# A change to a kernel

A Trainium2 kernel in raw Bass. Each change is traced through the code before it is run; then its result is given, and at the end why.

## The inputs

From the reference program:

~~~python
kernel_name = 'mk_adj_ffn_d1_adj_r2_02df37'
~~~

The reference program's inputs, by name, type and shape:

~~~text
x: float32 [128, 128, 256]
adj: float32 [128, 128, 128]
L0_gnn_Wv: float32 [256, 256]
L0_gnn_bv: float32 [256]
L0_gnn_aw: float32 [512, 1]
L0_gnn_ab: float32 [1]
L0_gnn_Wk: float32 [3, 256, 256]
L0_gnn_bk: float32 [3, 256]
L0_ffn_switch_w: float32 [16, 256]
L0_ffn_switch_b: float32 [16]
L0_ffn_expert_w: float32 [16, 256, 256]
L0_ffn_expert_b: float32 [16, 256]
~~~

## The kernel

This version passes the check below. Parts that the changes do not touch are left out, as marked.

~~~python
from contextlib import ExitStack
import concourse.bass as bass
from concourse import mybir
P = 128
ALU = mybir.AluOpType
ACT = mybir.ActivationFunctionType
F32 = mybir.dt.float32
F32R = mybir.dt.float32r
BF16 = mybir.dt.bfloat16
U32 = mybir.dt.uint32
I32 = mybir.dt.int32
AX_X = mybir.AxisListType.X
EPS = 1e-5
ROW_EPS = 1e-12
SLOPE = 0.2
CAPACITY_FACTOR = 1.2
BODY = 16
# ... lines 18 to 22 left out
LAG_ROUTE = 7
LAG_OUT = 10
LEAD_STATS = 7
LEAD_X0 = 2
LEAD_XT = 1
# ... lines 28 to 30 left out
def graph_then_experts(nc, x, adj, WvT, bv, aw, ab, Wk, bk, swT, sb_, ewT, eb, out):
    B, N, D = x.shape
    KT = D // P
    E = swT.shape[1]
    TOK = B * N
# ... lines 36 to 39 left out
    TILE_U = E * P
    ROW = D + 4
    NMR, RSTD, PROB, TOKEN = D, D + 1, D + 2, D + 3
    NV = 4
# ... lines 44 to 50 stand in the diff
    STEPPED = (NG - FIRST_STEP) * G
    LASTS = 2 * E - 1
    NT = STEPPED + LASTS
    assert N == P and Wk.shape[0] == 3 and B % BODY == 0 and G == 4
    rowbuf = nc.dram_tensor("rowbuf", [ROWS, ROW], F32, kind="Internal").ap()
    parts = nc.dram_tensor("parts", [2, E, D], F32R, kind="Internal").ap()
    with ExitStack() as ctx:
        def sb(name, shape, dt=F32):
            return ctx.enter_context(nc.sbuf_tensor(name, shape, dt))
        def psum(name):
            return ctx.enter_context(nc.psum_tensor(name, [P, 512], F32))
        def sem(name):
            return ctx.enter_context(nc.semaphore(name))
        ps_z0 = [psum("ps_z0a"), psum("ps_z0b")]
        ps_z12 = [psum("ps_z12a"), psum("ps_z12b")]
        ps_xt = psum("ps_xt")
        ps_t = psum("ps_t")
        ps_lg = [psum("ps_lga"), psum("ps_lgb")]
        ps_set = ps_lg[1]
        ps_log, ps_tile = ps_lg
        ps_bx = [*ps_z12, ps_tile]
        ps_by = ps_z0
        ident = sb("ident", [P, P])
# ... lines 74 to 80 stand in the diff
        lent = sb("lent", [P, RY, D])
        wvt = lent[:, 4:4 + KT, :]
        awt = sb("awt", [P, 2, KT])
        bvt = sb("bvt", [P, KT])
        bvb = lent[:, 6, :].rearrange("p (t m) -> p t m", t=KT)
        abt = sb("abt", [P, 1])
        first = sb("first", [P, G])
        cvec = sb("cvec", [P, NV])
        csum = sb("csum", [P, 2])
        cjs = sb("cjs", [P, 2])
# ... lines 91 to 94 left out
        w0r = lent_w[:].rearrange("p (t d) -> p t d", t=KT)
        w0h = sb("w0h", [P, KT, W0C], F32R)
        w0l = sb("w0l", [P, KT, W0C], F32R)
        lent_b = sb("lent_b", [P, 3 * D])
        bkr = lent_b[:].rearrange("p (k d) -> p k d", k=3)
        bias = sb("bias", [P, D])
        hb = sb("hb", [P, 2, D])
# ... lines 102 to 109 stand in the diff
        ain = sb("ain", [P, BODY, N])
        rows = sb("rows", [P, BODY, ROW])
        rin = sb("rin", [P, RI, ROW])
# ... lines 113 to 119 left out
        x0 = sb("x0", [P, RB, D])
        xth = sb("xth", [P, RB, D], F32R)
        xtl = sb("xtl", [P, RB, D], F32R)
# ... lines 123 to 180 left out
        d_v = sem("d_v")
        d_w12 = sem("d_w12")
        d_pair0 = sem("d_pair0")
# ... lines 184 to 189 stand in the diff
        s_w12l = sem("s_w12l")
        s_w0l = sem("s_w0l")
        s_bias = sem("s_bias")
        s_hb = sem("s_hb")
# ... lines 194 to 200 stand in the diff
        d_fill = sem("d_fill")
        d_scat = [sem(f"d_scat{q}") for q in range(NB)]
        d_out = [sem(f"d_out{q}") for q in range(2)]
        s_fill = sem("s_fill")
        s_passed = sem("s_passed")
        s_pc = sem("s_pc")
        s_vc = sem("s_vc")
        s_wh = sem("s_wh")
        s_pe0 = sem("s_pe0")
# ... lines 210 to 247 left out
        s_oh = sem("s_oh")
        s_pre = sem("s_pre")
        s_pos = sem("s_pos")
# ... lines 251 to 256 stand in the diff
        s_pick = sem("s_pick")
        s_tab = sem("s_tab")
        d_row = [sem(f"d_row{r}") for r in range(RI)]
# ... lines 260 to 263 left out
        b_y = sem("b_y")
# ... lines 265 to 268 left out
        def phase_a(eng, slot_fn, first, last):
            def run(it, lo, hi):
                for k in range(lo, hi):
                    slot_fn(it, k)
# ... lines 273 to 283 left out
        def bat(it, rel):
            return it * NB + rel // G
        def xr(i):
            return 2 + i % 2 if i < WOVEN else i % RB
        def before_in(i):
            return max((j for j in range(max(0, i - RB), i) if xr(j) == xr(i)), default=-1)
        def step_of(i):
            return min(i // G, STEPPED // G) + 1
        def woven(it, k):
            i = it * BODY + k - FIRST_STEP * G - LAG_TILE
            return i if 0 <= i < WOVEN else None
        IT, G30, G31 = PASSES - 1, BODY - 2 * G, BODY - G
        OUT_LEFT = B - LAG_OUT + 1
        fill = rin[:, RI - 1, :]
        ewh_f = ewh[:].rearrange("p e t f -> p (e t f)")
        ewl_f = ewl[:].rearrange("p e t f -> p (e t f)")
        ewr_f = ewr[:].rearrange("p e t f -> p (e t f)")
        EW = KT * D
        def piece_at(it, k):
            m = it * BODY + k - 1
# ... lines 304 to 309 stand in the diff
        def _(sp):
            xd = x.rearrange("(c g) n d -> c n g d", g=G)
            ad = adj.rearrange("(c g) n m -> c n g m", g=G)
            outd = out.rearrange("(c g) n d -> c n g d", g=G)
            def load(c, q):
                sp.dma_start(xin[:, q * G:(q + 1) * G, :], xd[c]).then_inc(d_x[q], 16)
                sp.dma_start(ain[:, q * G:(q + 1) * G, :], ad[c]).then_inc(d_a[q], 16)
            def load_expert(e):
# ... lines 318 to 323 stand in the diff
            sp.dma_start(awt[:], aw.rearrange("p (h t) -> p h t", h=2)).then_inc(d_v, 16)
            sp.dma_start(bvt[:], bv).then_inc(d_v, 16)
            sp.dma_start(abt[:], ab.rearrange("(a o) -> a o", a=1).to_broadcast([P, 1])).then_inc(d_v, 16)
            sp.dma_start(xin[:, G:2 * G, :], xd[1]).then_inc(d_x[1], 16)
            sp.dma_start(ain[:, 0:G, :], ad[0]).then_inc(d_a[0], 16)
            sp.dma_start(swb[:], sb_.rearrange("(a o) -> a o", a=1).to_broadcast([P, E])).then_inc(d_r, 16)
            sp.dma_start(sw[:], swT.rearrange("(t p) e -> p t e", p=P)).then_inc(d_r, 16)
            sp.dma_start(ain[:, G:2 * G, :], ad[1]).then_inc(d_a[1], 16)
            sp.dma_start(bkr, bk.rearrange("(a k) d -> a k d", a=1).to_broadcast([P, 3, D])).then_inc(d_bk, 16)
            sp.dma_start(ebr[:], eb).then_inc(d_eb, 16)
# ... lines 334 to 336 left out
            load_expert(1)
            def load_biases():
                sp.wait_ge(s_eb, 2)
# ... lines 340 to 348 stand in the diff
                sp.dma_start(outd[c], od[:, par * G:(par + 1) * G, :]).then_inc(d_out[par], 16)
            def load_tiles(i, m):
                _, firsts = nc.values_load_multi_w_load_instructions(
                    tab_row[0:1, i:i + m], [mybir.EngineType.SP], min_val=0, max_val=TOP)
                for i, first in zip(range(i, i + m), firsts):
                    if i >= RI:
                        sp.wait_ge(b_fin, i - RI + 1)
                    sp.dma_start(rin[:, i % RI, :], rowbuf[bass.ds(first, P, E), :]).then_inc(d_row[i % RI], 16)
            def load_step(c):
                sp.wait_ge(d_scat[c % NB], 16 * G * (c // NB + 1))
                if c == FIRST_STEP:
                    sp.wait_ge(d_fill, 16)
                if c >= FIRST_STEP:
                    sp.wait_ge(s_tab, c - FIRST_STEP + 1)
                    load_tiles((c - FIRST_STEP) * G, G)
            for c in range(NG + 1):
# ... lines 365 to 370 left out
                if c + NB < NG:
                    sp.wait_ge(s_x1, (c + 1) * G)
# ... lines 373 to 380 left out
            load_step(NG - 1)
            store(NG - 1)
            sp.wait_ge(s_tab, NG - FIRST_STEP + 1)
            for i in range(STEPPED, NT, G):
                load_tiles(i, min(G, NT - i))
            for par in range(2):
                sp.wait_ge(d_out[par], 16 * (B // G // 2))
            for r in range(RY):
                sp.wait_ge(b_sc[r], 16 * len(range(r, NT, RY)))
        @block.gpsimd
        def _(pool):
            pool.memset(fill, 0.0).then_inc(s_pc, 1)
            pool.wait_ge(s_pc, 1)
            pool.memset(rin[:, RI - 1, TOKEN:ROW], NOWHERE).then_inc(s_fill, 1)
            pool.memset(onesf[:], 1.0).then_inc(s_pc, 1)
            pool.memset(steps_bf[:], float(E)).then_inc(s_pc, 1)
# ... lines 397 to 405 stand in the diff
                               base=0, channel_multiplier=-1).then_inc(s_pc, 1)
            pool.iota(rev[:], pattern=[[0, G], [-1, E]], base=E, channel_multiplier=0,
                      allow_small_or_imprecise_dtypes=True).then_inc(s_pc, 1)
            pool.iota(pos[:, 1, G * E:(G + 1) * E], pattern=[[1, E]], base=0, channel_multiplier=0,
                      allow_small_or_imprecise_dtypes=True).then_inc(s_pc, 1)
            pool.iota(rows[:, 0:G, TOKEN], pattern=[[P, G]], base=0, channel_multiplier=1,
                      allow_small_or_imprecise_dtypes=True).then_inc(s_tok, 1)
            def slot_fn(it, k):
                g = k + LEAD_X0
                if valid(it, g):
                    q = g // G % 2
                    if it * BODY + g == 0:
                        pool.wait_ge(s_ve0, 1)
                        pool.tensor_tensor(r1[:, 0, 0:2], ve1[:, 0, 0:2], mhalf[:, 0:2], ALU.pow).then_inc(s_r0, 1)
                        pool.wait_ge(s_r0, 1)
                    elif it * BODY + g == 2:
                        pool.wait_ge(s_ve1, 1)
                        pool.tensor_tensor(r1[:, 0, 2:G], ve1[:, 0, 2:G], mhalf[:, 2:G], ALU.pow).then_inc(s_r1, 1)
                        pool.wait_ge(s_r1, 1)
                    elif g % G == 0:
                        pool.wait_ge(s_ve1, bat(it, g) + 1)
                        pool.tensor_tensor(r1[:, q, :], ve1[:, q, :], mhalf[:], ALU.pow).then_inc(s_r1, 1)
                        pool.wait_ge(s_r1, bat(it, g) + 1)
                    ge(pool, s_x0t, it * BODY + g - 1)
# ... lines 430 to 440 stand in the diff
                    row_factors(it, g)
                g = k - LAG_OUT
                if valid(it, g):
                    if it * BODY + g == 0:
# ... lines 445 to 452 stand in the diff
                pool.tensor_tensor(rows[:, r:r + G, RSTD], ve2[:, g // G % 2, :], mhalf[:],
# ... lines 454 to 460 stand in the diff
                    rp = (r - G) % BODY
                    pool.tensor_scalar(rows[:, r:r + G, TOKEN], rows[:, rp:rp + G, TOKEN],
                                       float(G * P), None, ALU.add).then_inc(s_tok, 1)
                pool.wait_ge(s_tok, bat(it, g) + 1)
                alone(pool)
            def row_scatter(it, g):
                r = g % BODY
                i = g // G % 2 * G + g % G
                pool.indirect_dma_start(
                    out=rowbuf, out_offset=bass.IndirectOffsetOnAxis(ap=idx[:, i:i + 1], axis=0),
                    in_=rows[:, r, :], in_offset=None, bounds_check=last_row, oob_is_err=False,
                ).then_inc(d_scat[r // G], 16)
            def scatter(i):
                c = min(i // G + FIRST_STEP, NG - 1)
                if i % G == 0 and i <= STEPPED - G:
                    if i == 0:
                        for b in range(c):
                            pool.wait_ge(d_out[b % 2], 16 * (b // 2 + 1))
                    pool.wait_ge(d_out[c % 2], 16 * (c // 2 + 1))
                pool.wait_ge(b_fin, i + 1)
                pool.indirect_dma_start(
                    out=out.rearrange("g n d -> (g n) d"),
                    out_offset=bass.IndirectOffsetOnAxis(ap=tok[:, i % RY:i % RY + 1], axis=0),
                    in_=yo[:, i % RY, :], in_offset=None, bounds_check=top_row, oob_is_err=False,
                ).then_inc(b_sc[i % RY], 16)
            pool.tensor_tensor(first[:], onesf[:, 0:G], mhalf[:], ALU.pow)
# ... lines 487 to 498 left out
            pool.memset(step_u[:], 0.0).then_inc(s_tk, 1)
            pool.wait_ge(s_tk, 9)
            pool.iota(step_u[:, :, E - 1], pattern=[[TILE_U, LASTS]], base=TILE_U, channel_multiplier=0,
# ... lines 502 to 520 stand in the diff
            w12d = [Wk[2].rearrange("(t p) d -> p t d", p=P), Wk[1].rearrange("(t p) d -> p t d", p=P)]
            for h in range(2):
                act.dma_start(w12r[:, :, h * D:(h + 1) * D], w12d[h]).then_inc(d_w12, 16)
            act.wait_ge(s_pc, 2)
            act.activation(e1[:, 0, 0:1], onesf[:, 0:1], ACT.Exp)
            act.dma_start(w0r[:, :, 0:D], Wk[0].rearrange("(t p) d -> p t d", p=P)).then_inc(d_w0, 16)
            def slot_fn(it, k):
                g = k + LEAD_XT
                gx = k - LAG_XFT
                if it == 0 and k == FILL_AT:
                    act.wait_ge(s_fill, 1)
                    act.dma_start(rowbuf[0:E * P].rearrange("(p o) r -> p o r", o=E),
                                  fill.rearrange("p (o r) -> p o r", o=1).to_broadcast([P, E, ROW])).then_inc(d_fill, 16)
                if valid(it, g):
                    act.wait_ge(s_x0t, it * BODY + g + 1)
                    act.copy(xth[:, g % 2, :], ps_xt[:, 0:D]).then_inc(s_x0h, 1)
# ... lines 537 to 539 left out
                if valid(it, g):
                    act.wait_ge(s_tt, it * BODY + g + 1)
                    act.copy(tt[:, g % 2, :], ps_t[:, P:2 * P]).then_inc(s_tte, 1)
# ... lines 543 to 545 left out
                if valid(it, g):
                    act.wait_ge(s_tz2, it * BODY + g + 1)
                    act.copy(z1[:, g % 2, :], ps_z12[g % 2][:, D:2 * D]).then_inc(s_z1, 1)
# ... lines 549 to 552 left out
                if valid(it, g):
                    act.wait_ge(s_st, it * BODY + g + 1)
                    ge(act, s_em, it * BODY + g - 1)
                    act.activation(e1[:, g % 2, :], ps_t[:, 0:P], ACT.Exp, bias=svs[:, g % 2, 1:2])
                    act.activation(e2[:, g % 2, :], ps_t[:, 0:P], ACT.Exp, bias=svs[:, g % 2, 2:3],
                                   scale=SLOPE).then_inc(s_e, 1)
                    act.wait_ge(s_z12, it * BODY + g + 1)
                    act.copy(z2[:, g % 2, :], ps_z12[g % 2][:, 0:D]).then_inc(s_z2, 1)
# ... lines 561 to 564 left out
                if g % G == 0 and valid(it, g):
                    q = g // G % 2
                    act.wait_ge(s_mv1, it * BODY + g + G)
                    act.mul(nm1[:, q, :], mv1[:, q * G:(q + 1) * G, 0], -1.0)
                    act.add(ve1[:, q, :], mv1[:, q * G:(q + 1) * G, 1], EPS).then_inc(s_ve1, 1)
                g = k - LAG_ROUTE
                if g % G == 0 and valid(it, g):
# ... lines 572 to 579 stand in the diff
            def turned_rows(it, g):
                act.wait_ge(s_xft, it * BODY + g + 1)
                act.copy(xft[:], ps_xt[:, D:2 * D]).then_inc(s_xfe, 1)
            def default_rows(it, g):
                b2 = g // G % 2
                j = g % G
                if j == 0:
                    act.wait_ge(s_slot, bat(it, g) + 1)
                    ge(act, d_out[b2], 16 * (bat(it, g) // 2))
                act.activation(od[:, b2 * G + j, :], rows[:, g % BODY, 0:D], ACT.Identity,
                               bias=oc[:, b2, j:j + 1], scale=oa[:, b2, j:j + 1]).then_inc(s_odw, 1)
            def row_moments(it, g):
# ... lines 592 to 594 left out
                act.add(ve2[:, q, :], mv2[:, q * G:(q + 1) * G, 1], EPS).then_inc(s_ve2, 1)
            def exponentials(it, g):
                act.wait_ge(s_df, bat(it, g) + 1)
                act.activation(ex[:], df[:], ACT.Exp).then_inc(s_ex, 1)
            def norm(i):
                act.wait_ge(d_row[i % RI], 16 * (i // RI + 1))
# ... lines 601 to 607 stand in the diff
                src = ps_tile if i < WOVEN else ps_bx[i % 3]
                act.copy(xth[:, xr(i), :], src[:, 0:D]).then_inc(b_hi, 1)
            def tile(i):
                if i + 1 < NT:
                    high(i + 1)
                if i + 3 < NT:
                    norm(i + 3)
            def first_moments(lo, signal):
                act.wait_ge(s_mv1, lo + 2)
                act.mul(nm1[:, 0, lo:lo + 2], mv1[:, lo:lo + 2, 0], -1.0)
                act.add(ve1[:, 0, lo:lo + 2], mv1[:, lo:lo + 2, 1], EPS).then_inc(signal, 1)
            first_moments(0, s_ve0)
            act.wait_ge(d_w12, 32)
            for kt in range(KT):
                act.copy(w12h[:, kt, :], w12r[:, kt, :]).then_inc(s_wh, 1)
            slot_fn(0, -LEAD_XT)
            first_moments(2, s_ve1)
            phase_a(act, slot_fn, 0, 1)
            turned_rows(IT, BODY - 2)
            norm(WOVEN)
            norm(WOVEN + 1)
            turned_rows(IT, BODY - 1)
            row_moments(IT, G31)
            high(WOVEN)
            default_rows(IT, OUT_LEFT - IT * BODY)
# ... lines 633 to 657 stand in the diff
                    dve.wait_ge(s_wh, kt + 1)
                    dve.tensor_tensor(w12l[:, kt, :], w12r[:, kt, :], w12h[:, kt, :].bitcast(F32),
                                      ALU.subtract).then_inc(s_w12l, 1)
            def attention_columns():
# ... lines 662 to 674 stand in the diff
                dve.tensor_tensor(bias[:], bkr[:, 0, :], bkr[:, 1, :], ALU.add).then_inc(s_bias, 1)
                dve.wait_ge(s_bias, 1)
                dve.tensor_tensor(bias[:], bias[:], bkr[:, 2, :], ALU.add).then_inc(s_bias, 1)
            def expert_biases(it, k):
# ... lines 679 to 681 left out
                if isinstance(it, int) and it == 0 and k == 1:
                    dve.wait_ge(s_eb, 1)
                    dve.tensor_tensor(ebl[:], ebr[:], ebh[:].bitcast(F32), ALU.subtract).then_inc(s_eb, 1)
            def slot_fn(it, k):
                def n(rel):
                    return it * BODY + rel + 1
                def step(lag):
                    c, rest = divmod(it * BODY + k - lag, G)
                    return c if rest == 0 and FIRST_STEP <= c < NG - 1 else None
                counts, chooses = step(LAG_ROUTE + 3), step(LAG_ROUTE + 4)
# ... lines 692 to 714 left out
                if valid(it, g):
# ... lines 716 to 718 left out
                    dve.tensor_tensor(xtl[:, g % 2, :], ps_xt[:, 0:D], xth[:, g % 2, :].bitcast(F32),
                                      ALU.subtract).then_inc(s_x0l, 1)
# ... lines 721 to 744 left out
                if valid(it, g):
                    dve.wait_ge(s_z0, n(g))
                    dve.tensor_tensor(svs[:, g % 2, :], ps_z0[g % 2][:, D:W0C], cvec[:], ALU.add).then_inc(s_sv, 1)
# ... lines 748 to 779 left out
                if counts is not None:
                    rises(counts)
                i = woven(it, k)
                if i is not None:
                    low(i)
# ... lines 785 to 791 stand in the diff
                if routes:
                    first_candidate(it, gr)
                g = k
# ... lines 795 to 802 left out
                if valid(it, g):
# ... lines 804 to 806 left out
                    dve.tensor_tensor_reduce(al[:, c, :], ain[:, g % BODY, :], em[:, c, :], 1.0, ROW_EPS,
                                             ALU.mult, ALU.add, rs[:, c:c + 1]).then_inc(s_al, 1)
# ... lines 809 to 815 left out
                if valid(it, g):
                    dve.wait_ge(s_ri, n(g))
                    dve.tensor_scalar(tm[:, c, :], al[:, c, :], ri[:, c:c + 1], None, ALU.mult).then_inc(s_tm, 1)
# ... lines 819 to 831 left out
            def biased_sum(it, g):
# ... lines 833 to 836 left out
                dve.tensor_tensor(hb[:, g % 2, :], ps_z0[g % 2][:, 0:D], bias[:], ALU.add).then_inc(s_hb, 1)
            def residual(it, g):
# ... lines 839 to 842 left out
                dve.wait_ge(s_hb, it * BODY + g + 1)
                dve.scalar_tensor_tensor(rows[:, r, 0:D], hb[:, g % 2, :], 0.0, xin[:, r, :], ALU.max,
                                         ALU.add).then_inc(s_x1, 1)
# ... lines 846 to 857 left out
            def centred():
                dve.wait_ge(s_sws, 1)
                dve.scalar_tensor_tensor(
                    swc[:], ps_log[:, 2 * G * E:2 * G * E + E].rearrange("p (o e) -> p o e", o=1)
                    .to_broadcast([P, KT, E]), -1.0 / D, sw[:], ALU.mult, ALU.add).then_inc(s_swc, 1)
            def scaled_logits(it, g):
# ... lines 864 to 867 left out
                dve.tensor_tensor(lg[:], per_expert(ps_log[:, g // G % 2 * G * E:(g // G % 2 + 1) * G * E]),
                                  over_experts(rows[:, r:r + G, RSTD]), ALU.mult).then_inc(s_lgr, 1)
            def add_bias(it, g):
# ... lines 871 to 874 left out
                dve.tensor_tensor(lg[:], lg[:], swb[:].rearrange("p (o e) -> p o e", o=1).to_broadcast([P, G, E]),
                                  ALU.add).then_inc(s_lgb, 1)
            def top_logit(it, g):
                dve.wait_ge(s_lgb, bat(it, g) + 1)
                dve.tensor_reduce(mx[:], lg[:], AX_X, ALU.max).then_inc(s_ro, 1)
            def differences(it, g):
                dve.wait_ge(s_ro, bat(it, g) * NRO + 1)
                dve.tensor_tensor(df[:], lg[:], over_experts(mx[:]), ALU.subtract).then_inc(s_df, 1)
            def candidates(it, g):
                dve.wait_ge(s_df, bat(it, g) + 1)
                dve.scalar_tensor_tensor(wr[:], df[:], 0.0, rev[:], ALU.is_equal, ALU.mult).then_inc(s_ro, 1)
            def first_candidate(it, g):
                dve.wait_ge(s_ro, bat(it, g) * NRO + 2)
# ... lines 888 to 962 left out
            def starts(c):
                after(c, 3)
                dve.tensor_tensor(start[:, 0:E], done[:], upto[:, 0:E], ALU.subtract).then_inc(s_pick, 1)
# ... lines 966 to 968 left out
            def rises(c):
                after(c, 4)
                dve.tensor_tensor(rise[:], start[:, 0:E], start[:, 1:1 + E], ALU.subtract).then_inc(s_pick, 1)
            def steps(c):
                after(c, 6)
                dve.tensor_tensor(pick[:, 0:G, :], step_u[:, 0:G, :], by_expert(rise[:], G),
                                  ALU.add).then_inc(s_pick, 1)
            def picked(c):
                after(c, 7)
                dve.tensor_tensor(pick[:, 0:G, :], pick[:, 0:G, :], past[:, 0:G, :], ALU.mult).then_inc(s_pick, 1)
            def tile_rows(c):
                after(c, 8)
                i = (c - FIRST_STEP) * G
                with nc.allow_low_precision(reason="whole numbers, summed in float32 and below 2**24"):
                    dve.tensor_reduce(tab_row[:, i:i + G], pick[:, 0:G, :], AX_X, ALU.add).then_inc(s_pick, 1)
# ... lines 984 to 991 left out
            def limits(c):
                dve.tensor_tensor(have[:], full[:, 1:1 + E], done[:], ALU.add).then_inc(s_pick, 1)
# ... lines 994 to 1010 left out
            def last_tiles(turn):
                def link(n, ins):
                    ins.then_inc(s_pick, 1)
                    after(NG, n)
# ... lines 1015 to 1042 left out
            def low(i):
                dve.wait_ge(b_hi, i + 1)
                src = ps_tile if i < WOVEN else ps_bx[i % 3]
                dve.tensor_tensor(xtl[:, xr(i), :], src[:, 0:D], xth[:, xr(i), :].bitcast(F32),
                                  ALU.subtract).then_inc(b_lo, 1)
            def finish(i):
                c, r = i % RY, i % RI
                src = ps_tile[:, D:2 * D] if i < WOVEN else ps_by[i % 2][:, 0:D]
                dve.wait_ge(b_y, i + 1)
                ge(dve, b_sc[c], 16 * (i // RY))
                if i < STEPPED:
                    dve.tensor_copy(tok[:, c:c + 1], rin[:, r, TOKEN:ROW])
                else:
                    dve.tensor_tensor(tok[:, c:c + 1], rin[:, r, TOKEN:ROW], mask[:, i - STEPPED:i - STEPPED + 1],
                                      ALU.max)
                dve.scalar_tensor_tensor(yo[:, c, :], src, rin[:, r, PROB:PROB + 1],
                                         rin[:, r, 0:D], ALU.mult, ALU.add).then_inc(b_fin, 1)
            def tile(i):
# ... lines 1061 to 1076 stand in the diff
            c = NG - 2
            norm_field(IT, G30)
            dropped(IT, G30)
            default_factors(IT, G30)
            row_of_token(IT, G30)
# ... lines 1082 to 1086 left out
            finish(WOVEN - 1)
# ... lines 1088 to 1090 left out
            low(WOVEN)
            starts(c)
            passed(c)
            scaled_logits(IT, G31)
            rises(c)
            add_bias(IT, G31)
            steps(c)
            top_logit(IT, G31)
            picked(c)
            differences(IT, G31)
            tile_rows(c)
            candidates(IT, G31)
            tile_experts(c)
            first_candidate(IT, G31)
            reached(c)
# ... lines 1106 to 1114 stand in the diff
            own_rows(IT, G31)
            norm_field(IT, G31)
            dropped(IT, G31)
            default_factors(IT, G31)
            row_of_token(IT, G31)
            finish(WOVEN + 1)
            last_step(NG - 1)
            for i in range(WOVEN + 2, NT):
                tile(i)
                if i < WOVEN + 8:
                    last_tiles(i - WOVEN - 2)
        @block.tensor
        def _(pe):
            def fillers(n, bank):
                for _ in range(n):
                    pe.matmul(bank[:, 0:P], ident[:], ident[:], start=True, stop=True, skip_group_check=True)
            def product(psum_out, part, lhs_h, lhs_l, rhs_h, rhs_l, start=False, stop=False):
                return pe.matmul(psum_out, lhs_l if part == 2 else lhs_h, rhs_l if part == 1 else rhs_h,
                                 start=start, stop=stop, skip_group_check=True)
            PARTS = [(part, t) for part in range(3) for t in range(KT)]
            def slot_fn(it, k):
# ... lines 1136 to 1138 left out
                def times_w(psum_out, w_h, w_l, steps, stop):
                    for part, t in steps:
                        ts = slice(t * P, (t + 1) * P)
                        mm = product(psum_out, part, xth[:, c, ts], xtl[:, c, ts], w_h[:, t, :], w_l[:, t, :],
                                     start=(part == 0 and t == 0), stop=stop and (part, t) == PARTS[-1])
                    return mm
                gx = k - LAG_XFT
                g = k + LEAD_XT
# ... lines 1147 to 1152 left out
                if valid(it, g):
                    pe.wait_ge(s_x0, n(g))
                    for t in range(KT):
# ... lines 1156 to 1162 stand in the diff
                if it * BODY + k == -LEAD_XT:
                    c = 0
                    times_w(ps_z12[0][:], w12h, w12l, PARTS[:3], False)
                if valid(it, k) and it * BODY + k > 0:
                    if valid(it, k - 2):
                        pe.wait_ge(s_z1, n(k - 2))
                    times_w(ps_z12[c][:], w12h, w12l, PARTS[:3], False)
                g = k - 1
                d = g % 2
                if valid(it, g):
                    pe.wait_ge(s_tm, n(g))
                    gr = k - LAG_ROUTE - 2
                    if gr % G == 0 and valid(it, gr):
                        pe.wait_ge(s_pos, bat(it, gr) + 1)
                    pe.transpose(ps_t[:, P:2 * P], tm[:, d, :], ident[:]).then_inc(s_tt, 1)
                if valid(it, k):
                    if valid(it, k - 2):
                        pe.wait_ge(s_hb, n(k - 2))
                    if it * BODY + k == 0:
                        pe.wait_ge(s_w0l, 1)
                    times_w(ps_z0[c][:, 0:W0C], w0h, w0l, PARTS, True).then_inc(s_z0, 1)
                if valid(it, g):
                    pe.wait_ge(s_tte, n(g))
                    pe.wait_ge(s_z2, n(g))
                    pe.matmul(ps_z12[d][:, D:2 * D], tt[:, d, :], z2[:, d, :], start=False, stop=True,
                              skip_group_check=True).then_inc(s_tz2, 1)
# ... lines 1189 to 1194 left out
                if valid(it, k):
# ... lines 1196 to 1199 left out
                    pe.transpose(ps_t[:, 0:P], svs[:, c, 0:1].to_broadcast([P, P]), ident[:]).then_inc(s_st, 1)
                    times_w(ps_z12[c][:], w12h, w12l, PARTS[4:], True).then_inc(s_z12, 1)
                if valid(it, gx):
                    logits(it, gx)
                if valid(it, g):
                    pe.wait_ge(s_z1, n(g))
                    pe.matmul(ps_z0[d][:, 0:D], tt[:, d, :], z1[:, d, :], start=False, stop=True,
                              skip_group_check=True).then_inc(s_tz1, 1)
                if it * BODY + k == 1:
                    pe.wait_ge(d_r, 32)
                    for t in range(KT):
                        mm = pe.matmul(ps_log[:, 2 * G * E:2 * G * E + E], onesf[:], sw[:, t, :],
                                       start=(t == 0), stop=(t == KT - 1))
                    mm.then_inc(s_sws, 1)
# ... lines 1214 to 1218 left out
            def turned_rows(it, g):
                ge(pe, s_xfe, it * BODY + g)
                pe.wait_ge(s_x1, it * BODY + g + 1)
                for t in range(KT):
                    mm = pe.transpose(ps_xt[:, D + t * P:D + (t + 1) * P], rows[:, g % BODY, t * P:(t + 1) * P],
                                      ident[:])
                mm.then_inc(s_xft, 1)
            def logits(it, g):
# ... lines 1227 to 1233 left out
                for t in range(KT):
                    mm = pe.matmul(ps_log[:, (b2 * G + j) * E:(b2 * G + j + 1) * E], xft[:, t * P:(t + 1) * P],
                                   swc[:, t, :], start=(t == 0), stop=(t == KT - 1), skip_group_check=True)
                if j == G - 1:
                    mm.then_inc(s_log, 1)
            def counts(it, g, alone_in_bank):
                pe.wait_ge(s_oh, bat(it, g) + 1)
                if alone_in_bank:
                    pe.wait_ge(s_pos, bat(it, g))
                ohf = oh[:, g // G % 2].rearrange("p g e -> p (g e)")
                o = 2 * P
                for sh in range(1, G + 1):
                    pe.matmul(ps_t[:, o + sh * E:o + (G + 1) * E], steps_bf[:], ohf[:, 0:(G + 1 - sh) * E],
                              start=(sh == 1), stop=False, skip_group_check=True)
                pe.matmul(ps_t[:, o:o + G * E], before_bf[:], ohf, start=False, stop=True,
                          skip_group_check=True).then_inc(s_pre, 1)
            def turn(i):
# ... lines 1251 to 1254 left out
                if i == WOVEN:
                    pe.wait_ge(s_z1, B)
                if WOVEN <= i < WOVEN + 3 and i % 3 == 2:
                    pe.wait_ge(b_fin, WOVEN)
                pe.wait_ge(b_xf, i + 1)
                dst = ps_tile if i < WOVEN else ps_bx[i % 3]
                for t in range(KT):
                    mm = pe.transpose(dst[:, t * P:(t + 1) * P], x0[:, xr(i), t * P:(t + 1) * P], ident[:])
                mm.then_inc(b_xt, 1)
            at = {}
            def experts_of(i, m):
                pe.wait_ge(s_tab, step_of(i))
                _, at_i = nc.values_load_multi_w_load_instructions(
                    tab_exp[0:1, i:i + m], [mybir.EngineType.PE], min_val=0, max_val=E - 1,
                    skip_runtime_bounds_check_because="VectorE makes each entry by an AND with E - 1")
                for j in range(m):
# ... lines 1271 to 1277 stand in the diff
                if i >= WOVEN + 2:
                    pe.wait_ge(b_fin, i - 1)
                if i < WOVEN and i % G == 0:
                    experts_of(i, G)
                e = at.pop(i)
                pe.wait_ge(b_lo, i + 1)
                y = ps_tile[:, D:2 * D] if i < WOVEN else ps_by[i % 2][:, 0:D]
                c = xr(i)
# ... lines 1286 to 1327 stand in the diff
    import numpy as np
    import concourse.bacc as bacc
    from concourse import mybir
    from concourse.bass_utils import run_bass_kernel_spmd
    ins = {
# ... lines 1333 to 1335 left out
        "ewT": np.transpose(L0_ffn_expert_w, (0, 2, 1)), "eb": L0_ffn_expert_b,
# ... lines 1337 to 1347 left out
~~~

## The check

Each version is built for the chip and then run in the instruction-level simulator with its race detector on. The run must end, and the outputs must be finite and agree with the reference within bounds. A version can fail by a data race, a semaphore race, a deadlock, NaN or inf, wrong values, a read of memory that it has not written, or a refusal by the build. The simulator fills memory that was never written with NaN and refuses most reads of bytes that still belong to an earlier tile.

## Change 1, to the kernel above

~~~diff
--- before.py
+++ after.py
@@ -44,7 +44,7 @@
     W0C = D + NV
     PASSES = B // BODY
     RB, RI, RY = 4, 8, 8
-    EPP = 2
+    EPP = 3
     NB = BODY // G
     NG = B // G
     WOVEN = B + 1 - FIRST_STEP * G - LAG_TILE
@@ -74,7 +74,6 @@
         onesf = sb("onesf", [P, P])
         steps_bf = sb("steps_bf", [P, P], BF16)
         before_bf = sb("before_bf", [P, P], BF16)
-        two_ones = sb("two_ones", [P, P], F32R)
         rev = sb("rev", [P, G, E])
         swb = sb("swb", [P, E])
         sw = sb("sw", [P, KT, E])
@@ -102,8 +101,8 @@
         ebr = sb("ebr", [E, D])
         ebh = sb("ebh", [E, D], F32R)
         ebl = sb("ebl", [E, D], F32R)
-        ebp = sb("ebp", [P, E * D], F32R)
         ewr = sb("ewr", [P, EPP, KT, D])
+        ewb = sb("ewb", [P, EPP, D])
         ewh = sb("ewh", [P, E, KT, D], F32R)
         ewl = sb("ewl", [P, E, KT, D], F32R)
         xin = sb("xin", [P, BODY, D])
@@ -184,6 +183,7 @@
         s_id = sem("s_id")
         s_ve0 = sem("s_ve0")
         s_r0 = sem("s_r0")
+        s_pe1 = sem("s_pe1")
         d_w0 = sem("d_w0")
         d_bk = sem("d_bk")
         d_r = sem("d_r")
@@ -194,7 +194,6 @@
         d_eb = sem("d_eb")
         d_ebp = sem("d_ebp")
         s_eb = sem("s_eb")
-        s_ebz = sem("s_ebz")
         d_ew = [sem(f"d_ew{q}") for q in range(EPP)]
         d_x = [sem(f"d_x{q}") for q in range(NB)]
         d_a = [sem(f"d_a{q}") for q in range(NB)]
@@ -251,6 +250,7 @@
         s_slot = sem("s_slot")
         s_tok = sem("s_tok")
         s_odw = sem("s_odw")
+        s_ewd = sem("s_ewd")
         s_ewh = sem("s_ewh")
         s_ewl = sem("s_ewl")
         s_tk = sem("s_tk")
@@ -304,6 +304,8 @@
             return m if 0 <= m < E * KT else None
         def piece(w, m):
             return w[:, m * D:(m + 1) * D]
+        def span(m):
+            return slice(0, P - m % KT)
         def staged(m):
             return ewr_f[:, m % (EPP * KT) * D:(m % (EPP * KT) + 1) * D]
         @block.sync
@@ -318,6 +320,7 @@
                 if e >= EPP:
                     sp.wait_ge(s_ewl, (e - EPP + 1) * KT)
                 sp.dma_start(ewr[:, e % EPP], ewT[e].rearrange("(t p) f -> p t f", p=P)).then_inc(d_ew[e % EPP], 16)
+                sp.dma_start(ewb[:, e % EPP], ewT[e, D - 1:D, :].to_broadcast([P, D])).then_inc(d_ew[e % EPP], 16)
             sp.dma_start(xin[:, 0:2, :], xd[0][:, 0:2, :]).then_inc(d_pair0, 16)
             sp.dma_start(xin[:, 2:G, :], xd[0][:, 2:G, :]).then_inc(d_x[0], 16)
             sp.dma_start(wvt, WvT.rearrange("(t p) d -> p t d", p=P)).then_inc(d_v, 16)
@@ -340,9 +343,8 @@
                 sp.dma_start(parts[0].bitcast(F32), ebh[:].bitcast(F32)).then_inc(d_ebp, 16)
                 sp.dma_start(parts[1].bitcast(F32), ebl[:].bitcast(F32)).then_inc(d_ebp, 16)
                 sp.wait_ge(d_ebp, 32)
-                sp.wait_ge(s_ebz, 2)
-                sp.dma_start(ebp[0:2, :].bitcast(F32),
-                             parts.rearrange("r e d -> r (e d)").bitcast(F32)).then_inc(d_ebp, 16)
+                sp.dma_start(ewh[P - 1:P, :, KT - 1, :].bitcast(F32), parts[0:1].bitcast(F32)).then_inc(d_ebp, 16)
+                sp.dma_start(ewl[P - 1:P, :, KT - 1, :].bitcast(F32), parts[1:2].bitcast(F32)).then_inc(d_ebp, 16)
             def store(c):
                 sp.wait_ge(s_odw, (c + 1) * G)
                 par = c % 2
@@ -397,9 +399,8 @@
             pool.memset(mhalf[:], -0.5).then_inc(s_pc, 1)
             pool.memset(cvec[:], 0.0).then_inc(s_pc, 1)
             pool.memset(w0r[:, :, D:W0C], 0.0).then_inc(s_pc, 1)
-            pool.memset(two_ones[:].bitcast(F32), 0.0).then_inc(s_pc, 1)
-            pool.wait_ge(s_pc, 7)
-            pool.memset(two_ones[0:2, :].bitcast(F32), 1.0).then_inc(s_pc, 1)
+            pool.wait_ge(s_pc, 6)
+            pool.memset(x0[:, 2:RB, D - 1:D], 1.0).then_inc(s_pc, 1)
             pool.affine_select(ident[:], onesf[:], pattern=[[1, P]], compare_op=ALU.is_equal, fill=0.0,
                                base=0, channel_multiplier=-1).then_inc(s_id, 1)
             pool.affine_select(before_bf[:], steps_bf[:], pattern=[[1, P]], compare_op=ALU.is_gt, fill=0.0,
@@ -430,11 +431,16 @@
                     alone(pool)
                     pool.tensor_scalar(x0[:, g % 2, :], xin[:, g % BODY, :], nm1[:, q, g % G:g % G + 1],
                                        r1[:, q, g % G:g % G + 1], ALU.add, ALU.mult).then_inc(s_x0, 1)
-                if it * BODY + k in (4, 5):
-                    half = (it * BODY + k - 4) * E * D // 2
-                    pool.memset(ebp[:, half:half + E * D // 2].bitcast(F32), 0.0).then_inc(s_ebz, 1)
+                m = piece_at(it, k + 1)
+                if m is not None:
+                    e = m // KT
+                    if m % KT == 0:
+                        pool.wait_ge(d_ew[e % EPP], 32 * (e // EPP + 1))
+                    pool.tensor_tensor(staged(m)[span(m)], staged(m)[span(m)], ewb[span(m), e % EPP, :],
+                                       ALU.subtract).then_inc(s_ewd, 1)
+                rows_first = it * BODY + k >= B - 1
                 i = woven(it, k - 1)
-                if i is not None:
+                if i is not None and not rows_first:
                     scatter(i)
                 g = k - LAG_X1 - G
                 if g % G == 0 and valid(it, g):
@@ -445,8 +451,11 @@
                         pool.wait_ge(d_fill, 16)
                         alone(pool)
                     if g % G == 0:
+                        pool.wait_ge(s_slot, bat(it, g) + 1)
                         tokens(it, g)
                     row_scatter(it, g)
+                if i is not None and rows_first:
+                    scatter(i)
             def row_factors(it, g):
                 r = g % BODY
                 pool.wait_ge(s_ve2, bat(it, g) + 1)
@@ -454,7 +463,6 @@
                                    ALU.pow).then_inc(s_r2, 1)
             def tokens(it, g):
                 r = g % BODY
-                pool.wait_ge(s_slot, bat(it, g) + 1)
                 if bat(it, g) > 0:
                     pool.wait_ge(s_tok, bat(it, g))
                     alone(pool)
@@ -502,19 +510,24 @@
                       allow_small_or_imprecise_dtypes=True).then_inc(s_tk, 1)
             last_row = pool.to_reg(ROWS - 1)
             top_row = pool.to_reg(TOK - 1)
-            pool.wait_ge(s_pc, 11)
+            pool.wait_ge(s_pc, 10)
             phase_a(pool, slot_fn, -LEAD_X0, 1)
             for g in range(OUT_LEFT - IT * BODY, G30):
                 row_scatter(IT, g)
             tokens(IT, G30)
+            pool.wait_ge(s_slot, NG - 1)
             row_scatter(IT, G30)
+            row_scatter(IT, G30 + 1)
             row_factors(IT, G31)
-            for g in range(G30 + 1, G31):
-                row_scatter(IT, g)
+            row_scatter(IT, G30 + 2)
+            row_scatter(IT, G30 + 3)
+            scatter(WOVEN - 1)
             tokens(IT, G31)
+            scatter(WOVEN)
+            pool.wait_ge(s_slot, NG)
             for g in range(G31, BODY):
                 row_scatter(IT, g)
-            for i in range(WOVEN - 1, NT):
+            for i in range(WOVEN + 1, NT):
                 scatter(i)
         @block.scalar
         def _(act):
@@ -572,8 +585,8 @@
                     exponentials(it, g)
                 m = piece_at(it, k + 1)
                 if m is not None:
-                    act.wait_ge(d_ew[m // KT % EPP], 16 * (m // KT // EPP + 1))
-                    act.copy(piece(ewh_f, m), staged(m)).then_inc(s_ewh, 1)
+                    act.wait_ge(s_ewd, m + 1)
+                    act.copy(piece(ewh_f, m)[span(m)], staged(m)[span(m)]).then_inc(s_ewh, 1)
                 i = woven(it, k + 1)
                 if i is not None:
                     norm(i)
@@ -601,7 +614,8 @@
                 ge(act, b_xt, before_in(i) + 1)
                 if i == WOVEN:
                     act.wait_ge(s_x0t, B)
-                act.activation(x0[:, xr(i), :], rin[:, i % RI, 0:D], ACT.Identity, bias=rin[:, i % RI, NMR:NMR + 1],
+                    act.copy(x0[:, 0:2, D - 1], onesf[:, 0:2])
+                act.activation(x0[:, xr(i), 0:D - 1], rin[:, i % RI, 0:D - 1], ACT.Identity, bias=rin[:, i % RI, NMR:NMR + 1],
                                scale=rin[:, i % RI, RSTD:RSTD + 1]).then_inc(b_xf, 1)
             def high(i):
                 act.wait_ge(b_xt, i + 1)
@@ -633,25 +647,22 @@
             norm(WOVEN + 2)
             high(WOVEN + 1)
             exponentials(IT, G31)
+            high(WOVEN + 2)
+            default_rows(IT, G30)
             norm(WOVEN + 3)
-            for g in range(OUT_LEFT + 1, G31 + IT * BODY):
-                default_rows(IT, g - IT * BODY)
-            for i in range(WOVEN + 1, NT):
+            default_rows(IT, G30 + 1)
+            norm(WOVEN + 4)
+            for i in range(WOVEN + 2, NT):
                 tile(i)
-                g = G31 + IT * BODY + i - WOVEN - 1
-                if g < B:
-                    default_rows(IT, g - IT * BODY)
+                g = G30 + 2 + i - WOVEN - 2
+                if g < BODY:
+                    default_rows(IT, g)
         @block.vector
         def _(dve):
             vc = [0]
             def link(ins):
                 vc[0] += 1
                 ins.then_inc(s_vc, 1)
-                dve.wait_ge(s_vc, vc[0])
-            def two_links(one, other):
-                vc[0] += 2
-                one.then_inc(s_vc, 1)
-                other.then_inc(s_vc, 1)
                 dve.wait_ge(s_vc, vc[0])
             def remainders():
                 for kt in range(KT):
@@ -662,13 +673,16 @@
                 dve.wait_ge(d_w0, 16)
                 dve.wait_ge(s_pe0, 1)
                 for kt in range(KT):
-                    dve.tensor_copy(w0r[:, kt, D:D + 2], ps_set[:, 2 * kt:2 * kt + 2])
-                link(dve.tensor_copy(cjs[:], ps_set[:, 2 * KT:2 * KT + 2]))
-                two_links(dve.tensor_scalar(w0r[:, :, D + 2], w0r[:, :, D + 1], SLOPE, None, ALU.mult),
-                          dve.tensor_tensor(csum[:, 0:1], cjs[:, 0:1], cjs[:, 1:2], ALU.add))
-                two_links(dve.tensor_copy(w0h[:], w0r),
-                          dve.tensor_tensor(cvec[:, 1:2], csum[:, 0:1], abt[:], ALU.add))
+                    two = dve.tensor_copy(w0r[:, kt, D:D + 2], ps_set[:, 2 * kt:2 * kt + 2])
+                link(two)
+                link(dve.tensor_scalar(w0r[:, :, D + 2], w0r[:, :, D + 1], SLOPE, None, ALU.mult))
+                link(dve.tensor_copy(w0h[:], w0r))
+            def attention_constants():
                 dve.tensor_tensor(w0l[:], w0r, w0h[:].bitcast(F32), ALU.subtract).then_inc(s_w0l, 1)
+                dve.wait_ge(s_pe1, 1)
+                link(dve.tensor_copy(cjs[:], ps_z0[1][:, 0:2]))
+                link(dve.tensor_tensor(csum[:, 0:1], cjs[:, 0:1], cjs[:, 1:2], ALU.add))
+                link(dve.tensor_tensor(cvec[:, 1:2], csum[:, 0:1], abt[:], ALU.add))
                 link(dve.tensor_scalar(cvec[:, 2:3], cvec[:, 1:2], SLOPE, None, ALU.mult))
             def hop_biases():
                 dve.wait_ge(d_bk, 16)
@@ -785,7 +799,7 @@
                 m = piece_at(it, k)
                 if m is not None:
                     dve.wait_ge(s_ewh, m + 1)
-                    dve.tensor_tensor(piece(ewl_f, m), staged(m), piece(ewh_f, m).bitcast(F32),
+                    dve.tensor_tensor(piece(ewl_f, m)[span(m)], staged(m)[span(m)], piece(ewh_f, m)[span(m)].bitcast(F32),
                                       ALU.subtract).then_inc(s_ewl, 1)
                 if counts is not None:
                     steps(counts)
@@ -1061,16 +1075,17 @@
                 if i + 1 < NT:
                     low(i + 1)
                 finish(i)
-            dve.wait_ge(s_pc, 11)
+            dve.wait_ge(s_pc, 10)
             for g in range(G):
                 input_stats(0, g)
                 input_moments(0, g)
             remainders()
-            slot_fn(0, -LEAD_XT)
             dve.wait_ge(d_v, 16 * 4)
             for t in range(KT):
                 link(dve.tensor_scalar(bvb[:, t, :], onesf[:], bvt[:, t:t + 1], None, ALU.mult))
             attention_columns()
+            slot_fn(0, -LEAD_XT)
+            attention_constants()
             slot_fn(0, 0)
             hop_biases()
             phase_a(dve, slot_fn, 1, 1)
@@ -1106,9 +1121,10 @@
             limits(c)
             one_hot(IT, G31)
             advanced(c)
-            tile(WOVEN)
+            low(WOVEN + 1)
             sum_probs(IT, G31)
             probability(IT, G31)
+            finish(WOVEN)
             low(WOVEN + 2)
             positions(IT, G31)
             own_positions(IT, G31)
@@ -1156,7 +1172,7 @@
                         mm = pe.transpose(ps_xt[:, t * P:(t + 1) * P], x0[:, g % 2, t * P:(t + 1) * P], ident[:])
                     mm.then_inc(s_x0t, 1)
                 if it * BODY + k == -LEAD_XT:
-                    fillers(3, ps_t)
+                    fillers(1, ps_t)
                     pe.wait_ge(s_x0h, 1)
                     pe.wait_ge(s_wh, KT)
                     pe.wait_ge(s_w12l, 1)
@@ -1271,7 +1287,7 @@
                     at[i + j] = at_i[j]
             def expert(i):
                 if i == 0:
-                    pe.wait_ge(d_ebp, 48)
+                    pe.wait_ge(d_ebp, 64)
                     pe.wait_ge(s_ewl, E * KT)
                 if i == WOVEN:
                     pe.wait_ge(s_hb, B)
@@ -1286,42 +1302,45 @@
                 for part, t in PARTS:
                     ts = slice(t * P, (t + 1) * P)
                     w = bass.ds(e * EW + t * D, D)
-                    product(y, part, xth[:, c, ts], xtl[:, c, ts], ewh_f[:, w], ewl_f[:, w],
-                            start=(part == 0 and t == 0))
-                pe.matmul(y, two_ones[:], ebp[:, bass.ds(e * D, D)], start=False, stop=True,
-                          skip_group_check=True).then_inc(b_y, 1)
+                    mm = product(y, part, xth[:, c, ts], xtl[:, c, ts], ewh_f[:, w], ewl_f[:, w],
+                                 start=(part == 0 and t == 0), stop=(part, t) == PARTS[-1])
+                mm.then_inc(b_y, 1)
             def tile(i):
                 expert(i)
                 if i + 1 < STEPPED and (i + 1) % G == 0:
                     experts_of(i + 1, G)
                 if i + 1 >= STEPPED and (i + 1 - STEPPED) % LOADED == 0:
                     experts_of(i + 1, min(LOADED, NT - i - 1))
-                if i == WOVEN + 1:
-                    counts(IT, G31, True)
                 if i + 2 < NT:
                     turn(i + 2)
+                if i == WOVEN:
+                    fillers(5, ps_z0[0])
+                    counts(IT, G31, True)
             pe.wait_ge(s_id, 1)
-            fillers(12, ps_t)
-            slot_fn(0, -LEAD_XT)
+            fillers(20, ps_t)
             pe.wait_ge(d_v, 16 * 4)
             for kt in range(KT):
                 for t in range(KT):
-                    pe.matmul(ps_set[:, 2 * kt:2 * kt + 2], wvt[:, t, kt * P:(kt + 1) * P], awt[:, :, t],
-                              start=(t == 0), stop=(t == KT - 1))
+                    mm = pe.matmul(ps_set[:, 2 * kt:2 * kt + 2], wvt[:, t, kt * P:(kt + 1) * P], awt[:, :, t],
+                                   start=(t == 0), stop=(t == KT - 1))
+            mm.then_inc(s_pe0, 1)
+            slot_fn(0, -LEAD_XT)
             pe.wait_ge(s_vc, KT)
             for t in range(KT):
-                mm = pe.matmul(ps_set[:, 2 * KT:2 * KT + 2], bvb[:, t, :], awt[:, :, t],
+                mm = pe.matmul(ps_z0[1][:, 0:2], bvb[:, t, :], awt[:, :, t],
                                start=(t == 0), stop=(t == KT - 1))
-            mm.then_inc(s_pe0, 1)
+            mm.then_inc(s_pe1, 1)
             phase_a(pe, slot_fn, 0, 1)
             logits(IT, BODY - 2)
+            pe.wait_ge(s_hb, B - 1)
+            fillers(3, ps_z0[0])
             turned_rows(IT, BODY - 1)
             turn(WOVEN)
+            fillers(3, ps_z0[0])
             turn(WOVEN + 1)
             logits(IT, BODY - 1)
-            tile(WOVEN)
-            tile(WOVEN + 1)
-            for i in range(WOVEN + 2, NT):
+            fillers(1, ps_z0[0])
+            for i in range(WOVEN, NT):
                 tile(i)
 def kernel(x, adj, L0_gnn_Wv, L0_gnn_bv, L0_gnn_aw, L0_gnn_ab, L0_gnn_Wk, L0_gnn_bk, L0_ffn_switch_w,
            L0_ffn_switch_b, L0_ffn_expert_w, L0_ffn_expert_b):
~~~

### Trace

1. Hunks in order.
- EPP goes 2→3. two_ones and ebp are removed, and ewb [P,EPP,D] is added.
- s_pe1 and s_ewd are added; s_ebz is removed. span(m) is new.
- load_expert issues a second DMA on the same d_ew.
- Bias rows go by DMA into ewh/ewl partition 127.
- Pool: the s_pc counts change, x0 column D-1 of slots 2..3 is set to one, staged weights are subtracted in place, and scatter, tokens and the s_slot waits move.
- ScalarE: s_ewd waits, 127-partition copies, norm over D-1 columns, and a new tail order.
- VectorE: attention set-up is split, its last product goes to ps_z0[1], and low/finish are reordered.
- TensorE: the bias matmul is gone, fillers go to ps_z0[0], and counts moves to tile(WOVEN).

2. Algebra. The bank layout `ps_z12[...][:, D:2 * D]` in 512 columns suggests D=256, KT=2. Normalised rows sum to zero, so x·W equals the sum over d<255 of x_d(W_d − W_255). Element 255 then becomes 1, with the bias as its weight row. Row 255 is t=1, partition 127, which is what `span(m)` leaves out for m%2=1. Rounding in the zero sum is at fp32 level. The split gives 1·(bias_h+bias_l), and the low part of 1 is 0. The values agree.

3. Staging. Piece m=0 has e=0, slot 0, wait 32. m=5 has e=2, columns 5·D. m=6 has e=3, slot 0, wait 64. `m % (EPP * KT)` equals (e%3)·2+t. Both DMAs of an expert count, and the wait is for the full 32. The next use of a slot waits for `s_ewl` ≥ (e−2)·2; for e=3 that is 2, so both pieces of expert 0 have been subtracted by VectorE. s_ewl follows s_ewh, which follows s_ewd, so Pool's reads of ewr and ewb are also finished.

4. Could Pool now deadlock? At slot k it handles m=k, after making x0 for k+2. ScalarE previously waited for the same expert in the same slot. Expert e waits for piece 2e−5, subtracted in VectorE slot 2e−4, while Pool wants expert e in slot 2e. No cycle appears. The SP calls for later experts are left out.

5. Bias rows. The ScalarE and VectorE writes of t=1 cover partitions 0..126; the DMAs write 127. `d_ebp` runs 16, 32 (waited for), then 64, and TensorE waits for 64. Shapes are [1,E,D] on both sides, in F32 views as before, so no cast occurs. Every byte the expert matmuls read has a writer.

6. Ones column. Slots 2 and 3 are set before Pool's `wait_ge(s_pc, 10)`, and row scatters, d_scat, d_row, b_xf carry that order to TensorE. The count is fill 1, onesf 2, steps_bf 3, mhalf 4, cvec 5, w0r 6, x0 7, before_bf 8, rev 9, pos 10. That matches 10. Slots 0 and 1 are used whole by phase A; ScalarE sets their ones after `s_x0t` ≥ B. ScalarE is strict FIFO and the following activation raises b_xf, as with the e1/e2 pair that shares one s_e. Norms write 0:D-1 only.

7. Attention set-up. TensorE signals s_pe0 after the ps_set products, runs slot −1, waits for s_vc ≥ KT, writes ps_z0[1][:, 0:2] and signals s_pe1. VectorE makes bvb before waiting for s_pe0, so neither blocks the other. Slot −1 on TensorE needs s_w12l from remainders(), which still comes first. Could slot 1's product overwrite ps_z0[1] before cjs is read? At k=1 TensorE first does `pe.wait_ge(s_tm, n(g))` for g=0, and tm comes after attention_constants on VectorE. Closed. w0h is linked before w0l, and cvec is linked before svs.

8. tokens without the s_slot wait in the tail. It writes TOKEN of rows that an old scatter may still read. For batch NG−2, row_factors already waited for s_ve2, derived from moments of the new rows; for NG−1, `row_factors(IT, G31)` precedes tokens. The residual writes must themselves follow the old scatter; their own waits are left out. Each row_scatter still follows its s_slot wait.

9. Pool tail. row_factors(G31) follows s_slot ≥ NG−1, given by row_of_token(IT, G30), which VectorE reaches before scaled_logits(G31). scatter(WOVEN-1) needs finish(WOVEN-1), also earlier. scatter(WOVEN) needs finish(WOVEN), which precedes the last row_of_token. No cycle.

10. TensorE/VectorE tail. expert(WOVEN) needs low(WOVEN); turn(WOVEN+2) needs norm(WOVEN+2), and at most b_fin=WOVEN among the printed waits. counts needs s_oh=NG, raised before low(WOVEN+1). finish(WOVEN) needs expert(WOVEN). low(WOVEN+2) needs high(WOVEN+2), after exponentials(G31), whose s_df is already up. positions follows counts. All can proceed.

11. ScalarE tail. Highs WOVEN..WOVEN+2 and norms to WOVEN+4 come before the loop; tile(WOVEN+2) continues with high WOVEN+3 and norm WOVEN+5, so none is skipped. Default rows are G30, G30+1, then six more: all eight.

12. Fillers. `s_hb` ≥ B−1 frees even bank ps_z0[0] before the first three. The five fillers in tile(WOVEN) come after expert(WOVEN), which writes ps_by[WOVEN%2]; an even WOVEN would destroy its product. WOVEN's parity is the opposite of LAG_TILE's, which is left out. WOVEN%4 cannot be 0, since `at.pop(WOVEN)` would find nothing. Batch rows are scattered up to lag 13, and norm runs at LAG_TILE−1, which fits 16 and so an odd WOVEN; the fillers would then hit the idle bank. This stays an inference.

13. Space. The change is 5120 bytes added against 512+1024·E removed, a saving at E=16. The Pool subtraction has three fp32 SBUF operands starting at partition 0, which is legal.

14. The printed lines show no fault. The riskiest new access is the filler write to ps_z0[0] after expert(WOVEN), which rests on odd WOVEN; the ps_z0[1] borrowing is closed by the s_tm wait. The forecast is a pass.

Verdict before the run: it passes the check (chance of passing: 77 in 100).

### Result

The version passed the check.

## Why change 1 passed

A near version failed with a data race:

~~~text
PsumBankConflict: PSUM bank conflict (core 0): PE WRITE(ps_lgb) and the earlier DVE READ(ps_lgb) both use PSUM bank 7, partitions 0-31, and nothing orders them: the earlier instruction is DVE instruction #14 and engine PE is only synchronized with DVE instructions through #12.
Prior Instruction I-6838 : DVE TensorCopy out=[dt.float32@lent_w_set+516:[[520, 128], [1, 2]]] in=[dt.float32@ps_lgb_set+2:[[512, 128], [1, 2]]]  update:S[s_vc]++1
[cut]
~~~

From that version to this one:

~~~diff
--- before.py
+++ after.py
@@ -681,5 +681,5 @@
                 dve.tensor_tensor(w0l[:], w0r, w0h[:].bitcast(F32), ALU.subtract).then_inc(s_w0l, 1)
                 dve.wait_ge(s_pe1, 1)
-                link(dve.tensor_copy(cjs[:], ps_set[:, 2 * KT:2 * KT + 2]))
+                link(dve.tensor_copy(cjs[:], ps_z0[1][:, 0:2]))
                 link(dve.tensor_tensor(csum[:, 0:1], cjs[:, 0:1], cjs[:, 1:2], ALU.add))
                 link(dve.tensor_tensor(cvec[:, 1:2], csum[:, 0:1], abt[:], ALU.add))
@@ -1328,5 +1328,5 @@
             pe.wait_ge(s_vc, KT)
             for t in range(KT):
-                mm = pe.matmul(ps_set[:, 2 * KT:2 * KT + 2], bvb[:, t, :], awt[:, :, t],
+                mm = pe.matmul(ps_z0[1][:, 0:2], bvb[:, t, :], awt[:, :, t],
                                start=(t == 0), stop=(t == KT - 1))
             mm.then_inc(s_pe1, 1)
~~~

The easiest break is the split of the attention set-up. TensorE now raises s_pe0 right after the `ps_set` products, so VectorE may copy them to `w0r` while TensorE goes on. TensorE's last wait before its `bvb` product is `pe.wait_ge(s_vc, KT)`, which the two `bvb` links satisfy; the `w0r` copies come later, and no earlier wait covers them. With these waits the product has to use another bank, and it does: `pe.matmul(ps_z0[1][:, 0:2], bvb[:, t, :], awt[:, :, t],`.

The near version wrote it to `ps_set[:, 2 * KT:2 * KT + 2]`. Its message names the pair: a PE write to `ps_lgb` against DVE #14, the copy with input offset 2 and output offset 516 = 260 + 256, so kt=1. PE was ordered only through #12, likely the second `bvb` link. The columns differ, but a bank conflict goes by bank and quadrant; both the message and the Trainium skill's PSUM page say so. The original kernel was protected because one s_pe0 followed all of these matmuls, the `bvb` product included.

The borrowed bank is also safe: `dve.wait_ge(s_pe1, 1)` precedes the `cjs` copy, and TensorE's slot 1 passes `pe.wait_ge(s_tm, n(g))` before it writes `ps_z0[1]`. That s_tm increment follows `attention_constants()` on VectorE.

On a chip. No chip run of this version is shown, and a pass in the simulator leaves that open.

The trace in hindsight. The forecast was right. Step 7 decided it: it followed s_pe0, s_vc, s_pe1 and s_tm and closed reuse of `ps_z0[1]`. It did not test the danger the new bank avoids, a product written into `ps_set` beside the `w0r` copies. Step 2 inferred D=256 and KT=2; the message's row of 520 = 2·260 agrees. Step 12 guessed at the left-out LAG_TILE for an odd WOVEN; with an even one the five fillers would overwrite the product in `ps_z0[0]` before `finish(WOVEN)`, so the pass supports odd. Step 13's E=16 agrees with the printed inputs: 5120 bytes added against 512 + 16384 = 16896 removed. Steps 4 and 8 leaned on left-out waits; the simulator pass clears them for this run.

To carry over. When one completion signal is split so that a reader starts earlier, check that every matmul issued after the earlier signal and not ordered after the read keeps out of the PSUM bank and quadrants the reader is using, whatever the columns. For a borrowed bank, find the wait that holds back its next writer until the read is done.
